# A change to a kernel

A Trainium2 kernel in raw Bass. Each change is traced through the code before it is run; then its result is given, and at the end why.

## The inputs

From the reference program:

~~~python
kernel_name = 'mk_cond_resid_d4_seqx_r4_4c448d'
~~~

The reference program's inputs, by name, type and shape:

~~~text
x: float32 [4, 512, 256]
itok_B_0_8: int32 [4]
itok_B_0_7: int32 [4]
itok_B_0_2: int32 [4]
L0_cond_W1: float32 [10, 256, 64]
L0_cond_b1: float32 [10, 64]
L0_cond_W2: float32 [10, 64, 256]
L0_cond_b2: float32 [10, 256]
L0_cond_gamma: float32 [10, 256]
L0_cond_beta: float32 [10, 256]
L1_cond_weight: float32 [8, 256, 256]
L1_cond_bias: float32 [8, 256]
L2_cond_expert_wi: float32 [4, 256, 1024]
L2_cond_expert_wo: float32 [4, 1024, 256]
L2_cond_share_wi: float32 [3, 256, 1024]
L2_cond_share_wo: float32 [3, 1024, 256]
L2_cond_gate_vecs: float32 [3, 4]
L2_cond_gate_w1: float32 [1024, 256]
L2_cond_gate_w2: float32 [256, 4]
L3_cond_W1: float32 [256, 64]
L3_cond_b1: float32 [64]
L3_cond_v: float32 [64]
~~~

## The kernel

This version passes the check below. Parts that the changes do not touch are left out, as marked.

~~~python
from contextlib import ExitStack
import concourse.bass as bass
from concourse import mybir
ALU = mybir.AluOpType
ACT = mybir.ActivationFunctionType
AX = mybir.AxisListType
F32 = mybir.dt.float32
F32R = mybir.dt.float32r
BF16 = mybir.dt.bfloat16
I32 = mybir.dt.int32
P = 128
NEG = -1e30
# ... lines 13 to 15 left out
    def __init__(self, sem, names, first=0):
        self.sem, self.names, self.first = sem, names.split(), first
    def at(self, i, name):
        return i * len(self.names) + (self.names.index(name) + 1 - self.first * len(self.names))
# ... lines 20 to 25 left out
):
    B, S, D = x.shape
    KD = D // P
    R = S // P
    A = L0_W1.shape[2]
    F = L2_share_wi.shape[2]
    CH = F // P
    NETS = 2 + L2_share_wi.shape[0]
    NG = NETS - 1
    SLOTS = NETS * CH
    PAIRS = SLOTS // 2
# ... lines 37 to 50 left out
    NET_AT = (2, 0, 1, 3, 4)
# ... lines 52 to 54 left out
    GATE_OF = (1, 0, 2, 3)
    GROUP_BANKS = ((1, 0), (2, 0), (1, 0), (2, 0))
    LATE_TSUM = SLOTS - CH
    HS = S // 2
    HALF0_END = SLOTS - CH // 2 - 1
    END_BASE, END_GATE = SLOTS // 2 + 2, HALF0_END + 2
    WARM_XT, WARM_SUBJ = 6, 3
    with ExitStack() as ctx:
        def sb(name, shape, dt=F32):
            return ctx.enter_context(nc.sbuf_tensor(name, shape, dt))
        def psum(name, shape):
            return ctx.enter_context(nc.psum_tensor(name, shape, F32))
        def sem(name):
            return ctx.enter_context(nc.semaphore(name))
# ... lines 69 to 71 left out
        ones = sb("ones", [P, P])
# ... lines 73 to 82 left out
        type_bc_i = sb("type_bc_i", [P, B], I32)
        type_bc = sb("type_bc", [P, B])
# ... lines 85 to 88 left out
        onehot = sb("onehot", [P, B, NT])
        pick = sb("pick", [P, B, NT])
        mix_done = sb("mix_done", [P, 1])
        NPAR = 6 + R
        par = sb("par", [P, B * NPAR])
        gate_w1 = sb("gate_w1", [P, NG * KD, D])
        gate_w2 = sb("gate_w2", [P, KD, NG])
# ... lines 96 to 142 left out
        hid_hi = sb("hid_hi", [P, HB, S], F32R)
        hid_lo = sb("hid_lo", [P, HB, S], F32R)
        netT = sb("netT", [P, NG, KD, S])
        x3T = sb("x3T", [P, KD, S])
        gate_acc = sb("gate_acc", [P, D])
        gate_acc_hi = sb("gate_acc_hi", [P, D], F32R)
# ... lines 149 to 154 stand in the diff
        gate_rec = sb("gate_rec", [P, 1])
        gates = sb("gates", [P, NG])
        attT = sb("attT", [A, S])
        att_split = sb("att_split", [2 * A, S], F32R)
        score_col = sb("score_col", [P, R])
        prefix_max = sb("prefix_max", [P, S + 1])
# ... lines 161 to 186 left out
        gate_w2_rows = values_end[:, 0:NG, 0:D]
        GATE_COPIES = P.bit_length() - 1
        assert NG <= R
# ... lines 190 to 201 left out
        BK = 32
        x_blocks, xT = next_x2T, x1T
        subj_blocks, subj_wT = subj_w, norm[:, 0:KD]
        row_blocks = netT[:, NG - 1].rearrange("p k s -> p (k s)")
        ps_hid = psum("ps_hid", [P, HB, S])
        ps_net = psum("ps_net", [P, 3, S])
        ps_side = psum("ps_side", [P, 2, S])
        types_in, small_in, gate_in = sem("types_in"), sem("small_in"), sem("gate_in")
# ... lines 210 to 214 left out
        zeros_ready, const_ready, const_step, rel_ready, att_w_ready = (
            sem("zeros_ready"), sem("const_ready"), sem("const_step"), sem("rel_ready"), sem("att_w_ready"))
        par_step, par_exp_done, mix_ready = sem("par_step"), sem("par_exp_done"), sem("mix_ready")
        x2_hi_ready, x2_lo_ready = sem("x2_hi_ready"), sem("x2_lo_ready")
        w_hi_ready, w_lo_ready, end_wo_lo_ready = sem("w_hi_ready"), sem("w_lo_ready"), sem("end_wo_lo_ready")
        first_wi_hi, first_wi_lo = sem("first_wi_hi"), sem("first_wi_lo")
# ... lines 221 to 226 stand in the diff
        a_act = Steps(sem("a_act"), "xhi0 xhi1 hid_below hid_up subj_w_hi x1hi0 x1hi1", 1)
        a_dve = Steps(sem("a_dve"), "w1_hi xT0 xT1 xlo0 xlo1 w2_hi w2_up b2_hi b2_lo subj_wT hid_sum hid_hi hid_lo subj_w_lo sum0 sum1 stats sums mean var_eps "
                                    "norm xb0 xb1 x1T0 x1T1 x1lo0 x1lo1 x2T0 x2T1", 1)
        a_pool = Steps(sem("a_pool"), "w1_lo w2_lo rstd", 1)
        p_pe = Steps(sem("p_pe"), "xT0 xT1 hid0 adapt0 adapt1 hid1 adapt2 adapt3 subj_wT normT0 normT1 y0 y1")
        p_act = Steps(sem("p_act"), "xT0 xT1 hid0 xb0 hid1 xb1 norm0 subj_wT norm1")
        p_dve = Steps(sem("p_dve"), "stats0 sum1 stats1 aggr0 var_eps0 stats2 norm0 sum3 stats3 aggr1 var_eps1 x1T00 x1T01 norm1 x1T10 x1T11")
        p_pool = Steps(sem("p_pool"), "rstd0 shift0 rstd1 shift1")
        gate_sum = Steps(sem("gate_added"), "g0k0 g0k1 g1k0 g1k1 g2k0 g2k1 g3k0 g3k1")
# ... lines 236 to 241 left out
        e_act = Steps(sem("e_act"), "last0 gate_h gate_exp gated0 gated1 att0 att1 rows0 rows1 score_col edge wgt0 wgt_hi0 exp0 tsum wgt1 wgt_hi1 exp1 late2 late3")
        e_dve = Steps(sem("e_dve"), "mask gate_max gate_rec gates comb0 comb1 comb2 comb3 mid last10 last11 ones prefix0 prefix1 suffix "
# ... lines 244 to 247 left out
        def c_steps(i, final):
            return (e_pe, e_act, e_dve, 0) if final else (c_pe, c_act, c_dve, i)
        def score_banks(final):
            return (ps_side[:, 0, HS:S], ps_side[:, 1, 0:HS]) if final else (ps_side[:, 1],)
        def tsum_bank(final):
            return ps_net[0:3 * G, 0, 0:VW] if final else ps_side[:, 0, 0:D]
        def tile_cols(t):
            return slice(t * P, (t + 1) * P)
        def pair_to_split(q, last):
            if last and q >= SLOTS - CH - 1:
                return PAIRS - 2 + q - (SLOTS - CH - 1) if q <= SLOTS - CH else None
            return q // 2 + AHEAD - 1 if q % 2 == 0 else None
        def split_by_vector(b, p):
            return b == B - 1 and p >= PAIRS - 2
        def second_slots(q, last):
            if last and q >= SLOTS - CH // 2:
                return (q - 2, q - 1) if q == SLOTS - CH // 2 else (q - 1,)
            own = (q - LAG,) if q >= LAG else ()
            return own + (tuple(range(SLOTS - LAG, SLOTS)) if q == SLOTS - 1 else ())
        def ring(b, q):
            return (b * SLOTS + q) % HB
        def rows_half(h):
            return slice(h * HS, (h + 1) * HS)
        def chunks(q, last):
            if not (last and q >= SLOTS - CH):
                return [(q // 2, q % 2, slice(0, S), slice(0, S))]
            pair, rows = PAIRS - CH // 2 + q % (CH // 2), rows_half(int(q > HALF0_END))
            return [(pair, 0, rows, rows_half(0)), (pair, 1, rows, rows_half(1))]
        LATE = B - 2
# ... lines 277 to 281 left out
        def out_bank(t, mode):
            if mode == "late":
                return (ps_net[:, 2], ps_net[:, 1], ps_hid[:, 0], ps_hid[:, 1])[t][:, 0:VW]
            if mode == "final":
                return (ps_hid[:, 2], ps_side[:, 0], ps_side[:, 1], ps_net[:, 0])[t][:, 0:VW]
            return ps_side[:, t % 2, 0:VW]
        def adapted_bank(r):
            return (ps_net[:, 0], ps_net[:, 1], ps_hid[:, 0], ps_hid[:, 1])[r][:, 0:D]
        def side_by_side(weights):
            return weights[:, :, 0:A], weights[:, :, A:2 * A]
        def set_bias_row(v, dve, here, done):
            one = slice(ONE_HI, ONE_HI + 1)
# ... lines 294 to 300 left out
        def _(sp):
            lang_row, subj_row, type_row = (a.rearrange("(o b) -> o b", o=1) for a in (lang_id, subj_id, type_id))
            def load_blocks(dst, src, sem):
                for k in range(KD):
                    for a in range(P // BK):
                        cols, part = slice(k * P + a * BK, k * P + (a + 1) * BK), slice(a * BK, (a + 1) * BK)
                        sp.dma_start(dst[part, k].rearrange("p (c e) -> p c e", e=BK),
                                     src[:, :, cols].rearrange("o (c j) e -> j (o c) e", j=BK)).then_inc(sem, 16)
            def place_rows(i):
                sp.wait_ge(c_dve.sem, c_dve.at(i, "row_blocks"))
                for a in range(P // BK):
                    for c in range(P // BK):
                        src = row_blocks[a * BK:(a + 1) * BK].rearrange("p (n s) -> p n s", s=P)[:, :, c * BK:(c + 1) * BK]
                        dst = x3_rows[c * BK:(c + 1) * BK].rearrange("p r (k d) -> p (r k) d", d=P)[:, :, a * BK:(a + 1) * BK]
                        sp.dma_start(dst, src).then_inc(rows_in, 16)
# ... lines 316 to 335 left out
            def load_resident():
                sp.dma_start(type_bc_i[:], type_id.rearrange("(o b) -> o b", o=1).to_broadcast([P, B])).then_inc(types_in, 16)
                sp.dma_start(gate_vecs[:], L2_gate_vecs.rearrange("(o t) e -> o (t e)", o=1).to_broadcast([P, NT * NE])).then_inc(small_in, 16)
                with nc.allow_non_contiguous_dma(reason="two vectors, one element to a partition"):
                    sp.dma_start(att_b[:], L3_b1.rearrange("(a o) -> a o", o=1)).then_inc(small_in, 16)
                    for part in (slice(0, A), slice(A, P)):
                        sp.dma_start(att_v[part], L3_v.rearrange("(a o) -> a o", o=1)).then_inc(small_in, 16)
                sp.dma_start(att_w[:], L3_W1.rearrange("(k p) a -> p k a", p=P)).then_inc(small_in, 16)
                sp.dma_start(gate_w2[:], L2_gate_w2.rearrange("(k p) g -> p k g", p=P)).then_inc(gate_in, 16)
            def load_gate():
                with nc.allow_non_contiguous_dma(reason="a small matrix, element by element into one row"):
                    for g in range(NG):
                        sp.dma_start(gate_w2_rows[0:1, g], L2_gate_w2[:, g:g + 1].rearrange("(o d) g -> o (d g)", o=1)).then_inc(gate_row_in, 16)
                sp.dma_start(gate_w1[:], L2_gate_w1.rearrange("(c p) d -> p c d", p=P)).then_inc(gate_in, 16)
            def load_half(b, h, kind):
# ... lines 351 to 353 left out
                cols = slice(part * (F // 2), (part + 1) * (F // 2))
                if net < 2:
                    e = bass.ds(kind + net, 1)
                    wi, wo = L2_expert_wi[e, :, cols], L2_expert_wo[e, cols]
                else:
                    wi, wo = L2_share_wi[net - 2:net - 1, :, cols], L2_share_wo[net - 2:net - 1, cols]
                sp.dma_start(raw_wi[:, slot], wi.rearrange("o (k p) f -> p (o k) f", p=P)).then_inc(raw_in[slot], 16)
                sp.dma_start(raw_wo[:, slot], wo.rearrange("o (c p) d -> p (o c) d", p=P)).then_inc(raw_in[slot], 16)
            def store(i, half):
                sp.wait_ge(c_dve.sem, c_dve.at(i, f"out{2 * half + 1}"))
                store_rows(sp, i, slice(2 * half, 2 * half + 2), out_rows)
            def batch(b, first, last):
                kind = None
                for h in range(HALVES):
# ... lines 368 to 379 left out
                    if first and 2 <= h < 2 + GATE_COPIES:
# ... lines 381 to 383 left out
                        else:
                            sp.wait_ge(gate_row_in, 16 * NG)
# ... lines 386 to 405 left out
            for t in (2, 3):
                sp.wait_ge(e_dve.sem, e_dve.at(0, f"out{t}"))
                store_rows(sp, B - 1, slice(t, t + 1), out_rows)
            sp.wait_ge(out_stored, 32 * B + 16)
        @block.tensor
        def _(pe):
            mm = nc.tensor.matmul
            def product(dst, pairs, before_lo=None, before_last_hi=None):
                for t, (lh, ll, rh, _) in enumerate(pairs):
                    if before_last_hi and t == len(pairs) - 1:
                        pe.wait_ge(*before_last_hi)
                    mm(dst, ll, rh, start=(t == 0), stop=False)
                    mm(dst, lh, rh, start=False, stop=False)
                if before_lo:
                    pe.wait_ge(*before_lo)
                for t, (lh, _, _, rl) in enumerate(pairs):
                    last = mm(dst, lh, rl, start=False, stop=(t == len(pairs) - 1))
                return last
            def product_both(dst, weights, before_lo):
                for k in range(KD):
                    mm(dst, weights[:, k], opT_hi[:, k], start=(k == 0), stop=False)
                pe.wait_ge(*before_lo)
                for k in range(KD):
                    last = mm(dst, weights[:, k], opT_lo[:, k], start=False, stop=(k == KD - 1))
# ... lines 430 to 436 left out
            def transpose_subj(bank):
                for k in range(KD):
                    for o in range(KD):
                        c = k * D + o * P
                        last = nc.tensor.transpose(bank[:, c:c + P], subj_w[:, o, k * P:(k + 1) * P], ident[:])
                        if k == o:
                            last = mm(bank[:, c:c + P], ident[:], ident[:], start=False, stop=True, skip_group_check=True)
                return last
            def adapt_half(bank, h):
                for r in (2 * h, 2 * h + 1):
                    c = slice((r % 2) * D, (r % 2 + 1) * D)
                    rows = slice(r * P, (r + 1) * P)
# ... lines 449 to 451 left out
            def stage_a(slot, i, after_c):
                if slot == A_SLOT["hid"]:
# ... lines 454 to 458 left out
                    product_both(ps_side[:, 0], w1_st, (a_dve.sem, a_dve.at(i, "xlo1"))).then_inc(a_pe.sem, 1)
                if slot == A_SLOT["adapt"]:
                    for t in range(2):
# ... lines 462 to 467 left out
                        adapt_half(ps_side[:, t], t).then_inc(a_pe.sem, 1)
                if 0 <= slot - A_SLOT["y"] < KD:
                    o = slot - A_SLOT["y"]
                    pe.wait_ge(a_act.sem, a_act.at(i, "x1hi0"))
                    product(ps_side[:, o], [(subj_wT_hi[:, k, o * P:(o + 1) * P], subj_wT_lo[:, k, o * P:(o + 1) * P],
                                             opT_hi[:, k], opT_lo[:, k]) for k in range(KD)],
                            (a_dve.sem, a_dve.at(i, "x1lo1")), (a_act.sem, a_act.at(i, "x1hi1"))).then_inc(a_pe.sem, 1)
            def prologue():
# ... lines 476 to 479 left out
                for h in range(2):
                    pe.wait_ge(x0_in[h], 16)
                    transpose_half(ps_side[:, h], x_rows, h).then_inc(p_pe.sem, 1)
# ... lines 483 to 487 left out
                transpose_subj(ps_net[:, 2]).then_inc(p_pe.sem, 1)
# ... lines 489 to 516 left out
            def normalised_rows(h):
# ... lines 518 to 520 left out
                transpose_half(ps_side[:, h], norm, h).then_inc(p_pe.sem, 1)
            def x2_part(h, o):
                for k in range(KD):
                    if o == 0:
                        pe.wait_ge(p_dve.sem, p_dve.at(0, f"x1T{h}{k}"))
                    last = mm(ps_net[:, h, o * HS:(o + 1) * HS], first_subj_wT[:, k, o * P:(o + 1) * P], x1T[:, k, rows_half(h)],
                              start=(o == 0 and k == 0), stop=(k == KD - 1), skip_group_check=True)
                return last
            def row_product(q, h):
                c, dst, rows = slice(q * P, (q + 1) * P), ps_hid[:, ring(0, q), rows_half(h)], rows_half(h)
                pe.wait_ge(first_wi_lo, 1)
                pe.wait_ge(x2_hi_ready, h + 1)
                for k in range(KD):
                    mm(dst, wi_lo[:, 0, k, c], x2T_hi[:, k, rows], start=(k == 0), stop=False)
                    mm(dst, wi_hi[:, 0, k, c], x2T_hi[:, k, rows], start=False, stop=False)
                pe.wait_ge(x2_lo_ready, h + 1)
                for k in range(KD):
                    last = mm(dst, wi_hi[:, 0, k, c], x2T_lo[:, k, rows], start=False, stop=(k == KD - 1))
                return last
            def keep_warm(n, bank):
                for _ in range(n):
                    mm(bank, zeros[:, 0:P], zeros[:], start=True, stop=True)
            def gate_row():
                mm(ps_side[:, 0, 0:D], ones_r[:], gate_acc_hi[:], start=True, stop=False)
# ... lines 545 to 555 stand in the diff
                    last = mm(ps_side[:, 1, 0:NG], gate_h[:, o], gate_w2[:, o], start=(o == 0), stop=(o == KD - 1))
                return last
            def transpose_rows(t, bank):
                for r in (2 * t, 2 * t + 1):
                    for k in range(KD):
                        c = (r % 2) * D + k * P
                        last = nc.tensor.transpose(bank[:, c:c + P], x3T[:, k, r * P:(r + 1) * P], ident[:])
                return last
            def stage_c(slot, i):
# ... lines 565 to 569 left out
                if slot == C_SLOT["att"]:
                    pe.wait_ge(att_w_ready, 2)
                    pe.wait_ge(c_act.sem, c_act.at(i, "x3hi1"))
                    product_both(ps_side[:, 0], att_w_st, (c_dve.sem, c_dve.at(i, "x3lo1"))).then_inc(c_pe.sem, 1)
                attention(slot, i, False)
            def normalised(slot, i):
                if 0 <= slot - A_SLOT["normT"] < KD:
                    k = slot - A_SLOT["normT"]
                    pe.wait_ge(a_dve.sem, a_dve.at(i, "norm"))
                    for r in range(R):
                        last = nc.tensor.transpose(ps_side[:, k, r * P:(r + 1) * P], norm[:, r, k * P:(k + 1) * P], ident[:])
# ... lines 581 to 598 left out
            def pooled(tiles, i, mode):
# ... lines 600 to 603 left out
                    mm(out_bank(t, mode), prob_hi[:, tile_cols(t)], val_hi[:, t], start=True, stop=False)
                    mm(out_bank(t, mode), prob_hi[:, tile_cols(t)], val_lo[:, t], start=False, stop=False)
                for t in tiles:
                    mm(out_bank(t, mode), prob_lo[:, tile_cols(t)], val_hi[:, t], start=False, stop=False)
                pe.wait_ge(c_dve.sem, c_dve.at(i, "wgt_lo"))
                for t in tiles:
# ... lines 610 to 619 stand in the diff
                    gate_scores().then_inc(e_pe.sem, 1)
            def last_attention():
                rows = score_banks(True)
                for h in range(2):
                    for k in range(KD):
                        pe.wait_ge(e_dve.sem, e_dve.at(0, f"last1{k}" if h else "comb3"))
                        last = mm(ps_hid[0:A, h, 0:HS], att_w[:, k], x3T[:, k, rows_half(h)], start=(k == 0), stop=(k == KD - 1))
                    last.then_inc(e_pe.sem, 1)
                for h in range(2):
                    pe.wait_ge(e_act.sem, e_act.at(0, f"att{h}"))
# ... lines 630 to 636 left out
                pe.wait_ge(e_act.sem, e_act.at(0, "rows1"))
                pooled((2, 3), LATE, "late")
                pe.wait_ge(e_dve.sem, e_dve.at(0, "ones"))
                pe.wait_ge(e_act.sem, e_act.at(0, "edge"))
# ... lines 641 to 645 left out
            def last_pooled(half):
                tiles = (2 * half, 2 * half + 1)
                pe.wait_ge(e_act.sem, e_act.at(0, f"exp{half}"))
# ... lines 649 to 656 left out
            def first_product(b, q, first, halved):
# ... lines 658 to 663 left out
                if not (first and q < HB):
                    pe.wait_ge(hid_lo_ready, b * SLOTS + q - HB + 1)
                for t, (pair, n, rows, cols) in enumerate(tiles):
                    w, c = pair % RING, slice(n * P, (n + 1) * P)
                    dst = ps_hid[:, ring(b, q), cols]
                    for k in range(KD):
                        if q == 0:
                            pe.wait_ge(x2_hi_ready, KD * b + k + 1)
                        mm(dst, wi_lo[:, w, k, c], x2T_hi[:, k, rows], start=(k == 0), stop=False)
                        mm(dst, wi_hi[:, w, k, c], x2T_hi[:, k, rows], start=False, stop=False)
                    for k in range(KD):
                        if q == 0:
                            pe.wait_ge(x2_lo_ready, KD * b + k + 1)
                        last = mm(dst, wi_hi[:, w, k, c], x2T_lo[:, k, rows], start=False, stop=(k == KD - 1))
                last.then_inc(hid_done, 1)
            def bank_free(b, net, k):
                if k == 1 and (net > 0 or b > 0):
                    by, i, name = evac_act, (b if net > 0 else b - 1), f"g{(net - 1) % NG}"
                elif k == 0 and (net >= 2 or b > 0):
                    by, i, name = evac_dve, (b if net >= 2 else b - 1), f"g{(net - 2) % NG}"
# ... lines 684 to 686 left out
            def second_product_halved(b, q):
                net, tiles, c = NG - 1, chunks(q, True), q % (CH // 2)
                w, half = tiles[0][0] % RING, int(q > HALF0_END)
                if c == 0:
                    bank_free(b, net, half)
                def term(wo, hid, n, k, start=False, stop=False):
                    return mm(ps_net[:, GROUP_BANKS[net][half], k * HS:(k + 1) * HS], wo[:, w, n, k * P:(k + 1) * P], hid[:, ring(b, q), tiles[n][3]],
                              start=start, stop=stop, skip_group_check=True)
                pe.wait_ge(hid_hi_ready, b * SLOTS + q + 1)
# ... lines 696 to 701 left out
                pe.wait_ge(hid_lo_ready, b * SLOTS + q + 1)
# ... lines 703 to 705 left out
                last.then_inc(net_chunk_done, 1)
            def second_product(b, q, first, halved):
                if halved and q >= SLOTS - CH:
# ... lines 709 to 711 left out
                pe.wait_ge(hid_hi_ready, b * SLOTS + q + 1)
                w = (q // 2) % RING
                for k in range(KD):
                    if opens:
                        bank_free(b, net, k)
                    cols, dst = slice(k * P, (k + 1) * P), ps_net[:, GROUP_BANKS[net][k]]
                    mm(dst, wo_hi[:, w, q % 2, cols], hid_hi[:, slot], start=opens, stop=False)
                    mm(dst, wo_lo[:, w, q % 2, cols], hid_hi[:, slot], start=False, stop=False)
                pe.wait_ge(hid_lo_ready, b * SLOTS + q + 1)
                for k in range(KD):
                    cols, dst = slice(k * P, (k + 1) * P), ps_net[:, GROUP_BANKS[net][k]]
                    last = mm(dst, wo_hi[:, w, q % 2, cols], hid_lo[:, slot], start=False, stop=closes)
                last.then_inc(net_chunk_done, 1)
            def batch(b, first, last):
                for q in range(SLOTS):
# ... lines 727 to 731 left out
                    if last and q == END_GATE:
# ... lines 733 to 739 left out
                    if last and q == END_GATE:
                        last_gates(q + 1)
                if last:
                    second_product(b, SLOTS - 1, first, last)
            prologue()
            batch(0, True, False)
            for b in range(1, B - 1):
                batch(b, False, False)
            batch(B - 1, False, True)
            last_attention()
        @block.scalar
        def _(act):
            fn = nc.scalar.activation
            def stage_a(slot, i, after_c):
# ... lines 754 to 759 left out
                if slot == A_SLOT["hid"]:
                    act.wait_ge(a_pe.sem, a_pe.at(i, "hid"))
                    fn(hT[0:A], ps_side[A:P, 0], ACT.Copy).then_inc(a_act.sem, 1)
# ... lines 763 to 772 left out
            def stage_c(slot, i):
# ... lines 774 to 780 left out
                if slot == C_SLOT["att"]:
                    act.wait_ge(c_pe.sem, c_pe.at(i, "att"))
                    fn(attT[:], ps_side[A:P, 0], ACT.Copy).then_inc(c_act.sem, 1)
# ... lines 784 to 805 left out
            def edge_exp(dve_s, act_s, n, dst, src):
                act.wait_ge(dve_s.sem, dve_s.at(n, "below"))
                fn(dst, src, ACT.Exp).then_inc(act_s.sem, 1)
# ... lines 809 to 812 left out
            def tile_sums_copy(pe_s, act_s, n, dst, final):
                act.wait_ge(pe_s.sem, pe_s.at(n, "tsum"))
                fn(dst, tsum_bank(final), ACT.Copy).then_inc(act_s.sem, 1)
            def gate_hidden():
                act.wait_ge(e_pe.sem, e_pe.at(0, "gate_h"))
                for o in range(KD):
                    last = fn(gate_h[:, o], ps_side[:, 0, o:o + 1].to_broadcast([P, P]), ACT.Relu)
                last.then_inc(e_act.sem, 1)
            def gated(n):
                half = netT[:, n, :, rows_half(1)]
                act.wait_ge(e_dve.sem, e_dve.at(0, "gates"))
# ... lines 824 to 830 stand in the diff
                    act.wait_ge(e_dve.sem, e_dve.at(0, "gate_max"))
                    fn(gate_e[:], ps_side[:, 1, 0:NG], ACT.Exp, bias=neg_gmax[:], accum_out=gate_den[:]).then_inc(e_act.sem, 1)
                if slot == END_GATE + 1:
                    gated(1)
            def last_rows():
                for h in range(2):
                    act.wait_ge(e_pe.sem, e_pe.at(0, f"att{h}"))
                    fn(attT[:, rows_half(h)], ps_hid[0:A, h, 0:HS], ACT.Tanh, bias=att_b[:]).then_inc(e_act.sem, 1)
                for h in range(2):
                    act.wait_ge(e_pe.sem, e_pe.at(0, f"rows{h}"))
                    fn(last_values[:, 2 * h:2 * h + 2, 0:D], ps_hid[:, h].rearrange("p (r d) -> p r d", d=D), ACT.Copy).then_inc(e_act.sem, 1)
                act.wait_ge(e_pe.sem, e_pe.at(0, "score_col"))
                fn(score_col[:], ps_hid[:, 2, 0:R], ACT.Copy).then_inc(e_act.sem, 1)
            def late_out():
                act.wait_ge(e_dve.sem, e_dve.at(0, "late_rden1"))
                for t in (2, 3):
                    fn(norm[:, t], out_bank(t, "late")[:, 0:D], ACT.Copy, scale=rden_late[:, t:t + 1]).then_inc(e_act.sem, 1)
            def last_probabilities():
                def weights(h):
# ... lines 850 to 852 left out
                    last.then_inc(e_act.sem, 1)
                    act.wait_ge(e_act.sem, e_act.at(0, f"wgt{h}"))
                    act.wait_ge(c_pe.sem, c_pe.at(LATE, "out3"))
                    fn(wgt_st[0:3 * G, rows_half(h)], wgt[0:3 * G, 1, rows_half(h)], ACT.Copy).then_inc(e_act.sem, 1)
                def probabilities(h):
# ... lines 858 to 860 left out
                    last.then_inc(e_act.sem, 1)
                edge_exp(e_dve, e_act, 0, edge_diag[:].rearrange("p (t w) -> p t w", w=3 * G + 1)[:, :, 0:3 * G:G],
# ... lines 863 to 865 left out
                tile_sums_copy(e_pe, e_act, 0, tsum[0:3 * G], True)
                weights(1)
                probabilities(1)
            def split_weights(b, p, free):
                w, half = p % RING, p // HP
                act.wait_ge(raw_in[half % 2], 32 * ((HALVES // 2) * b + half // 2 + 1))
                if free:
                    act.wait_ge(net_chunk_done, b * SLOTS + 2 * (p - RING) + 2)
                c = slice((p % HP) * 2 * P, (p % HP + 1) * 2 * P)
# ... lines 875 to 886 left out
            def evacuate(b, net):
                act.wait_ge(net_chunk_done, b * SLOTS + GROUP_END[net])
                if net == 0 and b > 0:
                    act.wait_ge(c_dve.sem, c_dve.at(b - 1, "comb13"))
                fn(netT[:, net, 1], ps_net[:, GROUP_BANKS[net][1]], ACT.Copy).then_inc(evac_act.sem, 1)
            def batch(b, first, last):
                for q in range(SLOTS):
                    if not (first and q < HB):
                        act.wait_ge(net_chunk_done, b * SLOTS + q - HB + 1)
                    if last and q == END_GATE + 1:
                        gated(0)
                    act.wait_ge(hid_done, b * SLOTS + q + 1)
# ... lines 899 to 918 left out
                if not last:
                    act.wait_ge(base_ready, b + 1)
                    split_x2(b + 1)
                    evacuate(b, NG - 1)
            def halves(bank):
                return bank.rearrange("p (k s) -> p k s", k=KD)
            for h in range(2):
                rows = slice(h * R // 2, (h + 1) * R // 2)
                act.dma_start(x_rows[:, rows], x[0:1, rows_half(h)].rearrange("o (r p) d -> p (o r) d", p=P)).then_inc(x0_in[h], 16)
            act.wait_ge(zeros_ready, 2)
            fn(score_col[:, 0:1], ones[:, 0:1], ACT.Copy)
            subj = act.value_load(subj_id.rearrange("(o b) -> o b", o=1)[0:1, 0:1], min_val=0, max_val=L1_weight.shape[0] - 1)
            for h in range(2):
                act.wait_ge(p_pe.sem, p_pe.at(0, f"xT{h}"))
                fn(x1T[:, :, rows_half(h)], halves(ps_side[:, h]), ACT.Copy).then_inc(p_act.sem, 1)
# ... lines 934 to 936 left out
            def x_beta(h):
                for k in range(KD):
                    last = fn(xbT[:, k, rows_half(h)], halves(ps_side[:, h])[:, k], ACT.Identity, bias=beta[:, k:k + 1])
# ... lines 940 to 953 left out
            net, cols = NET_AT[0] - 2, slice(0, F // 2)
            act.dma_start(raw_wi[:, 0], L2_share_wi[net:net + 1, :, cols].rearrange("o (k p) f -> p (o k) f", p=P)).then_inc(raw_in[0], 16)
            act.dma_start(raw_wo[:, 0], L2_share_wo[net:net + 1, cols].rearrange("o (c p) d -> p (o c) d", p=P)).then_inc(raw_in[0], 16)
# ... lines 957 to 962 left out
            fn(first_subj_wT.rearrange("p k d -> p (k d)"), ps_net[:, 2], ACT.Copy).then_inc(p_act.sem, 1)
# ... lines 964 to 970 left out
            for h in range(2):
                act.wait_ge(p_pe.sem, p_pe.at(0, f"y{h}"))
                for o in range(KD):
                    last = fn(x2T_hi[:, o, rows_half(h)], halves(ps_net[:, h])[:, o], ACT.Identity, bias=subj_b[:, o:o + 1])
                last.then_inc(x2_hi_ready, 1)
            batch(0, True, False)
            for b in range(1, B - 1):
                batch(b, False, False)
            batch(B - 1, False, True)
# ... lines 980 to 983 left out
            store_rows(act, LATE, slice(2, 4), norm)
        @block.vector
        def _(dve):
            v = nc.vector
            def stage_a(slot, i):
# ... lines 989 to 1012 left out
                if slot == A_SLOT["hid"]:
                    dve.wait_ge(a_act.sem, a_act.at(i, "hid_below"))
                    dve.wait_ge(b1_in, 16 * (i + 1))
                    v.scalar_tensor_tensor(out=hT[0:A], in0=ps_side[0:A, 0], scalar=b1[:], in1=hT[0:A],
# ... lines 1017 to 1025 left out
                if slot == A_SLOT["adapt"]:
                    dve.wait_ge(x_in, 16 * i)
                    for t in range(2):
                        dve.wait_ge(a_pe.sem, a_pe.at(i, f"adapt{t}"))
                        rows = slice(2 * t, 2 * t + 2)
                        v.tensor_tensor(norm[:, rows].rearrange("p r d -> p (r d)"), ps_side[:, t],
                                        x_rows[:, rows].rearrange("p r d -> p (r d)"), ALU.add).then_inc(a_dve.sem, 1)
                if slot == A_SLOT["stats"]:
                    here("sum1")
                    norm_steps(slice(0, R), here, lambda ins: ins.then_inc(a_dve.sem, 1))
# ... lines 1036 to 1040 left out
                if slot == A_SLOT["norm"]:
                    dve.wait_ge(a_pool.sem, a_pool.at(i, "rstd"))
                    for r in range(R):
                        last = v.tensor_scalar(norm[:, r], norm[:, r], mean[:, r:r + 1], rstd[:, r:r + 1], ALU.subtract, ALU.mult)
                    last.then_inc(a_dve.sem, 1)
                if 0 <= slot - A_SLOT["normT"] < KD:
# ... lines 1047 to 1049 left out
                    v.scalar_tensor_tensor(out=x1T[:, k], in0=ps_side[:, k], scalar=gamma[:, k:k + 1], in1=xbT[:, k],
                                           op0=ALU.mult, op1=ALU.add).then_inc(a_dve.sem, 1)
# ... lines 1052 to 1056 left out
                if 0 <= slot - A_SLOT["y"] < KD:
# ... lines 1058 to 1061 left out
                    v.scalar_tensor_tensor(out=next_x2T[:, k], in0=ps_side[:, k], scalar=subj_b[:, k:k + 1], in1=x1T[:, k],
                                           op0=ALU.add, op1=ALU.add).then_inc(a_dve.sem, 1)
            def make_mask(i, final):
                _, _, dve_s, n = c_steps(i, final)
                v.scalar_tensor_tensor(out=shut[:], in0=tile_sign[:], scalar=par_of(i)[:, 2:3], in1=own_tile[:], op0=ALU.is_equal, op1=ALU.max)
                v.tensor_scalar(mask[:], rel_sign[:], par_of(i)[:, 2:3], NEG, ALU.is_equal, ALU.mult).then_inc(dve_s.sem, 1)
            def gate_chain(part, i, final):
                pe_s, act_s, dve_s, n = c_steps(i, final)
                if part == 1:
# ... lines 1071 to 1074 left out
                    v.tensor_reduce(neg_gmax[:], ps_side[:, 1, 0:NG] if final else gate_logits[:], AX.X, ALU.max, negate=True).then_inc(dve_s.sem, 1)
                if part == 2:
                    dve.wait_ge(act_s.sem, act_s.at(n, "gate_exp"))
                    v.reciprocal(gate_rec[:], gate_den[:]).then_inc(dve_s.sem, 1)
                    dve.wait_ge(dve_s.sem, dve_s.at(n, "gate_rec"))
                    v.tensor_scalar(gates[:], gate_e[:], gate_rec[:, 0:1], None, ALU.mult).then_inc(dve_s.sem, 1)
                    dve.wait_ge(dve_s.sem, dve_s.at(n, "gates"))
                    dve.wait_ge(base_ready, i + 1)
# ... lines 1083 to 1088 stand in the diff
                for n in {END_GATE: (0,), END_GATE + 1: (1, 2), END_GATE + 2: (3,)}.get(slot, ()):
                    if n > 0:
                        dve.wait_ge(e_dve.sem, e_dve.at(0, f"comb{n - 1}"))
# ... lines 1092 to 1097 stand in the diff
                v.scalar_tensor_tensor(out=half, in0=netT[:, NG - 2, :, rows_half(1)],
                                       scalar=gates[:, GATE_OF[NG - 2]:GATE_OF[NG - 2] + 1], in1=half, op0=ALU.mult, op1=ALU.add).then_inc(e_dve.sem, 1)
                dve.wait_ge(e_dve.sem, e_dve.at(0, "mid"))
                dve.wait_ge(net_chunk_done, B * SLOTS)
                for k in range(KD):
                    v.scalar_tensor_tensor(out=half[:, k], in0=ps_net[:, GROUP_BANKS[NG - 1][1], k * HS:(k + 1) * HS],
                                           scalar=gates[:, GATE_OF[NG - 1]:GATE_OF[NG - 1] + 1], in1=half[:, k],
                                           op0=ALU.mult, op1=ALU.add).then_inc(e_dve.sem, 1)
                v.memset(last_values[:, :, D:VW], 1.0).then_inc(e_dve.sem, 1)
            def stage_c(slot, i):
# ... lines 1108 to 1111 left out
                if slot == C_SLOT["gate_split"]:
                    dve.wait_ge(gate_sum.sem, gate_sum.at(i, "g3k1"))
                    v.tensor_copy(gate_acc_hi[:], gate_acc[:]).then_inc(c_dve.sem, 1)
                    here("gate_hi")
                    v.tensor_tensor(gate_acc_lo[:], gate_acc[:], f32(gate_acc_hi[:]), ALU.subtract).then_inc(c_dve.sem, 1)
                if slot == C_SLOT["gate_scores"]:
# ... lines 1118 to 1120 left out
                    for g in range(NG):
                        last = v.scalar_tensor_tensor(out=prob[:].rearrange("p f (g d) -> p (f g) d", d=D)[:, g], in0=ps_side[:, 0, 0:D], scalar=0.0, in1=gate_w2_rows[:, g],
                                                      op0=ALU.max, op1=ALU.mult, accum_out=gate_logits[:, g:g + 1])
# ... lines 1124 to 1127 left out
                if 0 <= slot - C_SLOT["comb"] < NG:
                    n = slot - C_SLOT["comb"]
                    for k in range(KD):
                        if n > 0:
                            here(f"comb{k}{n - 1}")
                        v.scalar_tensor_tensor(out=x3T[:, k], in0=netT[:, n, k], scalar=gates[:, GATE_OF[n]:GATE_OF[n] + 1], in1=x3T[:, k],
                                               op0=ALU.mult, op1=ALU.add).then_inc(c_dve.sem, 1)
# ... lines 1135 to 1144 left out
                if slot == C_SLOT["att"]:
                    dve.wait_ge(c_act.sem, c_act.at(i, "att_below"))
                    v.scalar_tensor_tensor(out=attT[:], in0=ps_side[0:A, 0], scalar=att_b[:], in1=attT[:],
# ... lines 1148 to 1154 left out
            def prefix_scan(row, part, gate, initial):
                c = slice(part.start + 1, part.stop + 1)
                return v.tensor_tensor_scan(prefix_max[:, c], row, gate.to_broadcast([P, part.stop - part.start]), initial, ALU.max, ALU.min)
            def suffix_scan(row, part, gate, initial):
                c = slice(part.stop - 1, part.start - 1 if part.start else None, -1)
# ... lines 1160 to 1163 left out
            def max_with_suffix(part):
                c = slice(part.start + 1, part.stop + 1)
# ... lines 1166 to 1171 left out
            def tile_tops(i, par_c):
# ... lines 1173 to 1180 left out
                done(v.tensor_scalar(neg_top[:], tile_top[:], -1.0, None, ALU.mult))
# ... lines 1182 to 1198 left out
            def weight_bias():
                return v.tensor_scalar(w_bias[:], shut[:], NEG, own_top[:, 0:1], ALU.mult, ALU.add)
            def vector_tile_sums(i):
# ... lines 1202 to 1204 left out
                v.scalar_tensor_tensor(out=tile_pick[:], in0=tile_row[:], scalar=1.0, in1=tile_exp_sum[:], op0=ALU.mult, op1=ALU.mult,
                                       accum_out=tile_den[:, 0:1])
                for k in range(KD):
                    for t in range(R):
                        last = v.scalar_tensor_tensor(out=products[k][:, tile_cols(t)], in0=x3T[:, k, tile_cols(t)], scalar=1.0, in1=tile_exp[:, tile_cols(t)],
                                                      op0=ALU.mult, op1=ALU.mult, accum_out=tile_sums_T[:, k, t:t + 1])
# ... lines 1211 to 1222 left out
            def attention(slot, i, final):
                (row,), par_c, whole = score_banks(False), par_of(i), slice(0, S)
# ... lines 1225 to 1231 left out
                if slot == C_SLOT["scores"]:
                    dve.wait_ge(c_pe.sem, c_pe.at(i, "score_row"))
                    diag = prob[:, 0].rearrange("p (t j) -> p t j", j=P)
                    v.tensor_tensor(diag, row.rearrange("p (t j) -> p t j", j=P),
                                    ident[:].rearrange("p (o j) -> p o j", o=1).to_broadcast([P, R, P]), ALU.mult).then_inc(c_dve.sem, 1)
# ... lines 1237 to 1267 left out
            def last_attention():
# ... lines 1269 to 1283 left out
                dve.wait_ge(e_act.sem, e_act.at(0, "score_col"))
# ... lines 1285 to 1306 left out
                dve.wait_ge(e_act.sem, e_act.at(0, "tsum"))
# ... lines 1308 to 1334 left out
            def output(n, i):
# ... lines 1336 to 1343 left out
                for t in tiles:
                    v.scalar_tensor_tensor(out=out_rows[:, t], in0=out_bank(t, "loop")[:, 0:D], scalar=rden[:, t:t + 1], in1=x3_rows[:, t],
                                           op0=ALU.mult, op1=ALU.add).then_inc(c_dve.sem, 1)
# ... lines 1347 to 1474 left out
            def evacuate(b, net):
                dve.wait_ge(net_chunk_done, b * SLOTS + GROUP_END[net])
                v.tensor_copy(netT[:, net, 0], ps_net[:, GROUP_BANKS[net][0]]).then_inc(evac_dve.sem, 1)
            def add_gate_terms(i, net):
                if net == 0:
                    dve.wait_ge(gate_in, 32)
                for k in (0, 1):
# ... lines 1482 to 1484 left out
                    if net == 0 and k == 0:
                        v.tensor_scalar(gate_acc[:], weight, row, None, ALU.mult).then_inc(gate_sum.sem, 1)
                    else:
                        dve.wait_ge(gate_sum.sem, gate_sum.at(i, f"g{net}k{k}") - 1)
                        v.scalar_tensor_tensor(out=gate_acc[:], in0=weight, scalar=row, in1=gate_acc[:],
                                               op0=ALU.mult, op1=ALU.add).then_inc(gate_sum.sem, 1)
            def split_end_wo(p):
                w, half, t = p % RING, p // HP, slice(2 * (p % HP), 2 * (p % HP) + 2)
                dve.wait_ge(w_hi_ready, (B - 1) * PAIRS + p + 1)
                v.tensor_tensor(wo_lo[:, w], raw_wo[:, half % 2, t], f32(wo_hi[:, w]), ALU.subtract).then_inc(end_wo_lo_ready, 1)
            def batch(b, first, last):
                for q in range(SLOTS):
                    dve.wait_ge(hid_hi_ready, b * SLOTS + q + 1)
# ... lines 1498 to 1521 left out
            v.memset(ones[:], 1.0).then_inc(zeros_ready, 1)
# ... lines 1523 to 1544 left out
        def _(pool):
# ... lines 1546 to 1556 left out
            def last_rows():
                pool.wait_ge(base_ready, B)
                half = x3T[:, :, rows_half(1)]
                for n in range(NG - 2):
                    if n > 0:
                        pool.wait_ge(e_pool.sem, e_pool.at(0, f"comb{n - 1}"))
                    pool.wait_ge(e_act.sem, e_act.at(0, f"gated{n}"))
                    g.tensor_tensor(half, netT[:, n, :, rows_half(1)], half, ALU.add).then_inc(e_pool.sem, 1)
                part = slice(2 * G, 3 * G)
                for h in range(2):
                    rows = rows_half(h)
                    pool.wait_ge(e_act.sem, e_act.at(0, f"wgt_hi{h}"))
                    g.tensor_tensor(wgt_st[part, rows], wgt[part, 1, rows], f32(wgt_st[part, rows]), ALU.subtract).then_inc(e_pool.sem, 1)
                pool.wait_ge(e_pool.sem, e_pool.at(0, "wgt_lo1"))
                for t in (2, 3):
                    pool.wait_ge(e_act.sem, e_act.at(0, f"late{t}"))
# ... lines 1573 to 1604 left out
            for h in range(2):
# ... lines 1606 to 1609 left out
                g.tensor_tensor(neg_shift[:, r], neg_mean[:, r], rstd[:, r], ALU.mult).then_inc(p_pool.sem, 1)
# ... lines 1611 to 1631 left out
            g.tensor_scalar(jcol[:, 1], jcol_i[:], -1.0, float(S), ALU.mult, ALU.add).then_inc(rel_ready, 1)
# ... lines 1633 to 1659 left out
~~~

## The check

Each version is built for the chip and then run in the instruction-level simulator with its race detector on. The run must end, and the outputs must be finite and agree with the reference within bounds. A version can fail by a data race, a semaphore race, a deadlock, NaN or inf, wrong values, a read of memory that it has not written, or a refusal by the build. The simulator fills memory that was never written with NaN and refuses most reads of bytes that still belong to an earlier tile.

## Change 1, to the kernel above

~~~diff
--- before.py
+++ after.py
@@ -149,6 +149,7 @@
         gate_acc_lo = sb("gate_acc_lo", [P, D], F32R)
         gate_logits = sb("gate_logits", [P, NG])
         gate_h = subj_w[:, :, 0:P]
+        end_row = sb("end_row", [P, KD])
         neg_gmax = sb("neg_gmax", [P, 1])
         gate_e = sb("gate_e", [P, NG])
         gate_den = sb("gate_den", [P, 1])
@@ -221,6 +222,7 @@
         hid_done, hid_hi_ready, hid_lo_ready = sem("hid_done"), sem("hid_hi_ready"), sem("hid_lo_ready")
         net_chunk_done = sem("net_chunk_done")
         base_ready = sem("base_ready")
+        end_row_ready = sem("end_row_ready")
         evac_act = Steps(sem("evac_act"), "g0 g1 g2 g3")
         evac_dve = Steps(sem("evac_dve"), "g0 g1 g2 g3")
         a_pe = Steps(sem("a_pe"), "hid adapt0 adapt1 normT0 normT1 y0 y1", 1)
@@ -545,11 +547,7 @@
                 return mm(ps_side[:, 0, 0:D], ones_r[:], gate_acc_lo[:], start=False, stop=True)
             def gate_columns():
                 for o in range(KD):
-                    cols, dst = slice(o * P, (o + 1) * P), ps_side[:, 0, o:o + 1]
-                    mm(dst, gate_acc[:, cols], ones[:, 0:1], start=(o == 0), stop=False, skip_group_check=True)
-                    for k in range(KD):
-                        last = mm(dst, gate_w1[:, GATE_OF[NG - 1] * KD + k, cols], netT[:, NG - 1, k, 0:1],
-                                  start=False, stop=(k == KD - 1), skip_group_check=True)
+                    last = mm(ps_side[:, 0, o:o + 1], gate_acc[:, o * P:(o + 1) * P], ones[:, 0:1], start=(o == 0), stop=True, skip_group_check=True)
                 return last
             def gate_scores():
                 for o in range(KD):
@@ -610,10 +608,8 @@
                     mm(out_bank(t, mode), wgt_st[:, tile_cols(t)], tsum[:], start=False, stop=True).then_inc(c_pe.sem, 1)
             def last_gates(slot):
                 if slot == END_GATE:
-                    pe.wait_ge(gate_in, 32)
-                    pe.wait_ge(gate_sum.sem, gate_sum.at(B - 1, "g2k1"))
                     pe.wait_ge(c_dve.sem, c_dve.at(LATE, "tsum_lo"))
-                    pe.wait_ge(e_act.sem, e_act.at(0, "last0"))
+                    pe.wait_ge(gate_sum.sem, gate_sum.at(B - 1, "g3k1"))
                     gate_columns().then_inc(e_pe.sem, 1)
                 if slot == END_GATE + 1:
                     pe.wait_ge(e_act.sem, e_act.at(0, "gate_h"))
@@ -824,7 +820,7 @@
                 fn(half, half, ACT.Copy, scale=gates[:, GATE_OF[n]:GATE_OF[n] + 1]).then_inc(e_act.sem, 1)
             def last_gates(slot):
                 if slot == END_GATE - 1:
-                    act.wait_ge(net_chunk_done, (B - 1) * SLOTS + HALF0_END + 1)
+                    act.wait_ge(end_row_ready, 1)
                     fn(netT[:, NG - 1, :, 0:HS], ps_net[:, GROUP_BANKS[NG - 1][0]].rearrange("p (k s) -> p k s", k=KD), ACT.Copy).then_inc(e_act.sem, 1)
                     gate_hidden()
                 if slot == END_GATE:
@@ -1083,6 +1079,8 @@
             def last_gates(slot):
                 if slot == SLOTS - CH + 1:
                     make_mask(B - 1, True)
+                if slot == END_GATE - 1:
+                    last_gate_terms()
                 if slot == END_GATE:
                     for part in (1, 2):
                         gate_chain(part, B - 1, True)
@@ -1092,6 +1090,14 @@
                     half = x3T[:, :, rows_half(0)]
                     v.scalar_tensor_tensor(out=half, in0=netT[:, n, :, rows_half(0)], scalar=gates[:, GATE_OF[n]:GATE_OF[n] + 1], in1=half,
                                            op0=ALU.mult, op1=ALU.add).then_inc(e_dve.sem, 1)
+            def last_gate_terms():
+                dve.wait_ge(net_chunk_done, (B - 1) * SLOTS + HALF0_END + 1)
+                v.tensor_copy(end_row[:], ps_net[:, GROUP_BANKS[NG - 1][0]].rearrange("p (k s) -> p k s", k=KD)[:, :, 0]).then_inc(end_row_ready, 1)
+                dve.wait_ge(end_row_ready, 1)
+                for k in range(KD):
+                    dve.wait_ge(gate_sum.sem, gate_sum.at(B - 1, f"g{NG - 1}k{k}") - 1)
+                    v.scalar_tensor_tensor(out=gate_acc[:], in0=gate_w1[:, GATE_OF[NG - 1] * KD + k], scalar=end_row[:, k:k + 1], in1=gate_acc[:],
+                                           op0=ALU.mult, op1=ALU.add).then_inc(gate_sum.sem, 1)
             def last_rows():
                 half = x3T[:, :, rows_half(1)]
                 dve.wait_ge(e_pool.sem, e_pool.at(0, "comb1"))
~~~

### Trace

1. Hunks in order.
 - `end_row`: new SBUF F32 [P, KD].
 - `end_row_ready`: new semaphore.
 - `gate_columns`: drops the `gate_w1` × `netT[:, NG-1]` matmuls and keeps one matmul per o into `ps_side[:, 0, o:o+1]`.
 - PE `last_gates`: drops the waits on `gate_in` 32 and `last0`, and raises the `gate_sum` wait from g2k1 to g3k1.
 - ACT `last_gates`: the `net_chunk_done` wait becomes `end_row_ready` 1.
 - DVE `last_gates`: calls the new `last_gate_terms` at `END_GATE - 1`. That function reads the `ps_net` bank `GROUP_BANKS[3][0]` = 2 and updates `gate_acc` in place, with `gate_sum` +2.

2. Sizes. The step names g0..g3 with k0 and k1 give NG = 4, KD = 2, NETS = 5. DVE uses slot END_GATE+2, which must lie inside the loop. CH = 8 satisfies this: SLOTS = 40, HALF0_END = 35, END_GATE = 37, last slot 39. `F = L2_share_wi.shape[2]` is 1024, so CH = 8 is the working value. `end_row` takes 8 bytes per partition, so a space sum is not needed.

3. Arithmetic. The old column o was the sum over p of `gate_acc[p, o*P+j]` plus the sum over k and p of `gate_w1[p, GATE_OF[3]*KD+k, o*P+j] * netT[p, 3, k, 0]`. The new code folds that second term into `gate_acc` with the same weight index and the scalar `end_row[:, k:k+1]`. Then `ones[:, 0:1]` sums over partitions. `end_row` takes columns 0 and HS of bank 2, since `"p (k s) -> p k s"` with k = 2 gives s = 256 = HS. Those are row 0 of each k, exactly what the ACT copy put into `netT[:, NG-1, k, 0]`. The value is unchanged apart from rounding order.

4. Does o = 1 with `start=False` accumulate onto stale data? At o = 0, `start=True` clears the bits of the whole 2 KiB bank in all four quadrants (M = 128) and sets column 0. The o = 1 matmul finds column 1 clear and overwrites; per the PSUM page of the Trainium skill, a clear bit means overwrite. `stop=True` on both has no hardware effect there. The value is right.

5. Legality. `tensor_copy` reads two fp32 PSUM elements at stride 256 and writes [P, 2] to SBUF. The `scalar_tensor_tensor` has all-SBUF F32 operands of [P, D], a [P, 1] pointer scalar, and output equal to in1, the shape already used in `add_gate_terms`. All partitions start at 0. Every operand fits DVE's rules.

6. The DVE chain. The copy increments `end_row_ready` to 1 and DVE waits for 1 before using it as a scalar, so the same-engine read-after-write is covered. For k = 0 the wait is `at(B-1, "g3k0") - 1` = 8(B-1)+6, the g2k1 count. For k = 1 it is 8(B-1)+7, reached by the k = 0 instruction. PE waits 8(B-1)+8. Each in-place update of `gate_acc` is ordered after the previous one.

7. Bank 2 accesses. Half 0 of net 3 (q = 32..35) accumulates into bank 2; half 1 goes to `GROUP_BANKS[3][1]` = 0. DVE waits `net_chunk_done` 40(B-1)+36, which the last matmul of q = 35 supplies. Can ACT's copy out of bank 2 meet the DVE read? ACT waits `end_row_ready`, which fires when the DVE copy completes, so the two readers are serial. ACT also inherits the matmul ordering through DVE. That closes the removed `net_chunk_done` wait.

8. PE's lost `last0` wait. Next PE writer of bank 2: `out_bank(0, "late")` is `ps_net[:, 2]`. The visible placement of late pooling follows `e_act` waits for `att{h}`, and already at END_GATE+1 PE waits `gate_h`, count 2 of `e_act`, which includes `last0`. PE no longer reads `netT[:, 3]`, so that data dependence is gone.

9. Did `last0` also protect `ps_side[:, 0]` against ACT's earlier reads, such as `tsum_bank(False)`? The `tsum_lo` wait remains. In addition, g3k1 comes from DVE in slot 36, after `dve.wait_ge(hid_hi_ready, b * SLOTS + q + 1)` for q = 36. This orders ACT work issued ahead of that increment before `gate_columns`. The increment itself lies in unprinted lines.

10. The lost `gate_in` 32. PE still reads `gate_w2` in `gate_scores`. DVE waits `gate_in` 32 in `add_gate_terms` at net 0, and PE waits on a `gate_sum` value that follows it. The loads are covered transitively, and DVE's own `gate_w1` read is covered directly.

11. Cycle check.
 - PE slot 36: first product 36, then `second_slots(36)` = (34, 35), bringing `net_chunk_done` to 36 in this batch. It needs `hid_lo` of q = 35, which is DVE slot 35 work.
 - DVE slot 36: waits `hid_hi` of q = 36, then net_chunk 36, then increments g3k1.
 - ACT slot 36: waits `end_row_ready`, then in `gate_hidden` the PE step `gate_h`.
 - PE slot 37: `gate_columns` waits g3k1 only from DVE and `tsum_lo`, not ACT slot 37. First product 37 needs a ring slot freed by an older `hid_lo`.
 - PE `last_gates(38)` waits `gate_h` from ACT, which needs only `gate_columns`.
 No cycle appears if ACT emits `hid_hi` 36 before its `last_gates(36)`. That order is in unprinted lines. Likewise, g2k1 must be issued by DVE before slot 36; group 2's slots end just before net 3's, but the call site is unprinted.

12. Another wait on `gate_sum`: `stage_c` waits `at(i, "g3k1")` for earlier batches, values at most 8(B-1), below the new increments. `end_row_ready` has one increment and two waits at 1, with no ambiguity. `gate_acc` readers for LATE precede the last batch's g0k0 as before. `last_gate_terms` is defined after `last_gates` in the same scope but before use. The new names resolve.

13. Forecast. Values, bank order, scalar visibility and transitive waits all close on printed lines. The riskiest new access is the DVE read of bank 2 beside ACT's copy, closed by `act.wait_ge(end_row_ready, 1)`. The residual risk is a hang from unprinted placement in ACT or DVE slot 36. A pass is expected.

Verdict before the run: it passes the check (chance of passing: 84 in 100).

### Result

The version passed the check. It also gave the right result on a Trainium2 chip.

## Why change 1 passed

A near version failed with a data race:

~~~text
PsumBankConflict: PSUM bank conflict (core 0): Activation READ(ps_net) and the earlier DVE READ(ps_net) both use PSUM bank 5, partitions 0-31, and nothing orders them: the earlier instruction is DVE instruction #613 and engine Activation is only synchronized with DVE instructions through #611.
Prior Instruction I-6068 : DVE TensorCopy wait:S[net_chunk_done]>=156 out=[dt.float32@end_row_set:[[2, 128], [1, 2]]] in=[dt.float32@ps_net_set+1024:[[1536, 128], [256, 2]]]  update:S[end_row_ready]++1
[cut]
~~~

From that version to this one:

~~~diff
--- before.py
+++ after.py
@@ -821,5 +821,5 @@
             def last_gates(slot):
                 if slot == END_GATE - 1:
-                    act.wait_ge(net_chunk_done, (B - 1) * SLOTS + HALF0_END + 1)
+                    act.wait_ge(end_row_ready, 1)
                     fn(netT[:, NG - 1, :, 0:HS], ps_net[:, GROUP_BANKS[NG - 1][0]].rearrange("p (k s) -> p k s", k=KD), ACT.Copy).then_inc(e_act.sem, 1)
                     gate_hidden()
~~~

The easiest place to break was PSUM bank `GROUP_BANKS[NG - 1][0]` = 2 of `ps_net`. The new DVE `tensor_copy` into `end_row` and ACT's older copy into `netT[:, NG - 1, :, 0:HS]` both read it, after the same matmuls.

In the near version ACT still waited on `net_chunk_done`, `(B - 1) * SLOTS + HALF0_END + 1`, the same value the DVE copy waits on (156 in the message). One PE increment therefore released both engines, and nothing ordered ACT after DVE: "Activation is only synchronized with DVE instructions through #611", while the read is #613. The input offset 1024, at 512 words a bank, is `ps_net` bank 2, which the message calls bank 5.

Here ACT waits `act.wait_ge(end_row_ready, 1)`. The DVE copy itself raises that semaphore on completion, so the two reads are serial. The DVE copy waited for the matmuls, so ACT inherits that order too.

The rule comes from the message and from the Trainium skill's PSUM page: two engines may not access one bank and quadrant together, two reads included. In the chip measurements on that page, ScalarE-read with VectorE-read raised the collision. The near version on a chip: not run.

The trace in hindsight. The forecast was right. Step 7 decided it: "the two readers are serial" through `end_row_ready`, exactly the order missing in the near version.

The 156 in the message fits step 2's working value: CH = 8, SLOTS = 40, HALF0_END = 35 and B = 4 give 3·40 + 36 = 156.

Steps 9, 11 and 12 rested partly on left-out lines: the `hid_hi_ready` increment, the place where `last_gates` is called in slot 36, the call site of g2k1, and the placement of the LATE readers of `gate_acc`. The pass settles the hang doubt of steps 11 and 13 for this run, and the chip gave the right result.

To carry over. When a change adds a second engine's read of a PSUM bank and quadrant, check that one reader is ordered after the other's completion, as here by a wait on a semaphore the other raises on completion; a shared wait on the producing matmul releases both readers together.
